# A change to a kernel

A Trainium2 kernel in raw Bass. Each change is traced through the code before it is run; then its result is given, and at the end why.

## The inputs

From the reference program:

~~~python
kernel_name = 'mk_flamingo_gated_d4_seqx_r8_41e615'
~~~

The reference program's inputs, by name, type and shape:

~~~text
x: float32 [4, 256, 256]
ctx_1024: float32 [4, 256, 128]
fside_BxSx2_0: float32 [4, 256, 2]
fside_BxS2xS2_0: float32 [4, 256, 256]
g_xattn: float32 [4]
g_ffn: float32 [4]
L0_xattn_in_proj_w: float32 [256, 128]
L0_xattn_conv_w: float32 [256, 4]
L0_xattn_conv_b: float32 [256]
L0_xattn_x_proj_w: float32 [40, 256]
L0_xattn_dt_proj_w: float32 [256, 8]
L0_xattn_dt_proj_b: float32 [256]
L0_xattn_A_log: float32 [256, 16]
L0_xattn_D: float32 [256]
L0_ffn_A: float32 [8, 64, 256]
L0_ffn_B: float32 [8, 256, 64]
L0_ffn_Wr: float32 [8, 256]
L0_ffn_br: float32 [8]
L1_xattn_Wq: float32 [256, 2048]
L1_xattn_Wk: float32 [128, 2048]
L1_xattn_Wv: float32 [128, 2048]
L1_xattn_Wo: float32 [2048, 256]
L1_xattn_gq: float32 [128]
L1_xattn_gk: float32 [128]
L1_ffn_w_gate: float32 [1024, 256]
L1_ffn_w_up: float32 [1024, 256]
L1_ffn_w_down: float32 [256, 1024]
L2_xattn_Wq: float32 [256, 256]
L2_xattn_Wkv: float32 [128, 512]
L2_xattn_Wout: float32 [256, 256]
L2_xattn_bout: float32 [256]
L2_ffn_gate_w: float32 [8, 256]
L2_ffn_w_up: float32 [8, 1024, 256]
L2_ffn_w_down: float32 [8, 256, 512]
L3_ffn_gate_w: float32 [256, 768]
L3_ffn_up_w: float32 [256, 768]
L3_ffn_down_w: float32 [768, 256]
L3_ffn_gate_scale: float32 [768]
L3_ffn_up_scale: float32 [768]
L3_ffn_down_scale: float32 [256]
~~~

## The kernel

This version passes the check below. Parts that the changes do not touch are left out, as marked.

~~~python
from contextlib import ExitStack
import numpy as np
import concourse.bass as bass
from concourse import mybir
ALU = mybir.AluOpType
ACT = mybir.ActivationFunctionType
AX = mybir.AxisListType
F32 = mybir.dt.float32
BF16 = mybir.dt.bfloat16
F16 = mybir.dt.float16
P = 128
NB, SEQ, DM = 4, 256, 256
NT = NB * SEQ // P
NTOK = NB * SEQ
DC = DM // P
CTX = 128
HALF = 512
# ... lines 18 to 29 left out
class Core:
    def __init__(self, nc, ctx, dram):
        self.nc, self.dram = nc, dram
        sb = lambda name, shape, dt=F32: ctx.enter_context(nc.sbuf_tensor(name, shape, dt))
        self.X = sb("X", [P, NT, DM])
        self.xn = sb("xn", [P, NT, DM])
        self.xnT = sb("xnT", [P, DC, NTOK])
        self.stats = sb("stats", [P, NT, 6])
        self.meanvar = sb("meanvar", [P, NT, 2])
        self.rstd = sb("rstd", [P, NT])
# ... lines 40 to 44 left out
        self.bank = ctx.enter_context(nc.psum_tensor("bank", [P, 8, HALF], F32))
        self.past = []
        self.xn_rows, self.x_rows = (nc.dram_tensor(n, [NTOK + P, DM], F32).ap() for n in ("moe_xn_rows", "moe_x_rows"))
        self.dump_zero = nc.alloc_semaphore(name="dump_zero")
        self.blank = sb("blank", [P, DM])
    def hold_ternary(self, ctx):
        sb = lambda name, shape, dt=F32: ctx.enter_context(self.nc.sbuf_tensor(name, shape, dt))
# ... lines 52 to 54 left out
        sb = lambda name, shape, dt=F32: ctx.enter_context(self.nc.sbuf_tensor(name, shape, dt))
# ... lines 56 to 65 left out
        sb = lambda name, shape, dt=F32: ctx.enter_context(self.nc.sbuf_tensor(name, shape, dt))
        self.wup, self.wdn = sb("wup", [P, 8, DC * 2 * HALF]), sb("wdn", [P, 8, HALF // P * DM])
    def hold_rounded(self, ctx):
        sb = lambda name, shape, dt=F32: ctx.enter_context(self.nc.sbuf_tensor(name, shape, dt))
# ... lines 70 to 77 left out
class Stage:
    def __init__(self, core, name):
        self.core, self.nc, self.name = core, core.nc, name
# ... lines 81 to 95 left out
    def sb(self, name, shape, dt=F32):
        return self.stack.enter_context(self.nc.sbuf_tensor(f"{self.name}_{name}", shape, dt))
# ... lines 98 to 100 left out
    def look_ahead(self):
        self.ahead_stats, self.ahead_aggr, self.ahead_root = (self.sem(n) for n in ("ahead_stats", "ahead_aggr", "ahead_root"))
    def ahead_stats_of(self, dve, tiles):
        c = self.core
        for t in tiles:
            dve.bn_stats(c.stats[:, t, :], c.X[:, t, :]).then_inc(self.ahead_stats, 1)
    def ahead_aggr_of(self, dve, tiles):
        c = self.core
        for t in tiles:
            dve.wait_ge(self.ahead_stats, t + 1)
            dve.bn_aggr(c.meanvar[:, t, :], c.stats[:, t, :]).then_inc(self.ahead_aggr, 1)
    def ahead_roots(self, act):
        c = self.core
        for h in range(2):
            cols = slice(h * NT // 2, (h + 1) * NT // 2)
            act.wait_ge(self.ahead_aggr, (h + 1) * NT // 2)
            act.activation(c.rstd[:, cols], c.meanvar[:, cols, 1], ACT.Sqrt, bias=c.eps[:, 0:1]).then_inc(self.ahead_root, 1)
    def ahead_reciprocal(self, dve, h):
        cols = slice(h * NT // 2, (h + 1) * NT // 2)
        dve.wait_ge(self.ahead_root, h + 1)
        dve.reciprocal(self.core.rstd[:, cols], self.core.rstd[:, cols])
    def normalise_vector(self, dve):
        c = self.core
        for t in range(NT):
            dve.tensor_scalar(c.xn[:, t, :], c.X[:, t, :], c.meanvar[:, t, 0:1], c.rstd[:, t:t + 1],
                              ALU.subtract, ALU.mult).then_inc(self.xn_ready, 1)
    def norm_vector(self, dve, complete=None):
# ... lines 128 to 137 left out
        for h, tiles in enumerate(halves):
# ... lines 139 to 142 left out
            for t in tiles:
                dve.tensor_scalar(c.xn[:, t, :], c.X[:, t, :], c.meanvar[:, t, 0:1], c.rstd[:, t:t + 1],
                                  ALU.subtract, ALU.mult).then_inc(self.xn_ready, 1)
# ... lines 146 to 153 left out
    def norm_root_half(self, act, h):
# ... lines 155 to 157 left out
        act.activation(c.rstd[:, cols], c.meanvar[:, cols, 1], ACT.Sqrt, bias=c.eps[:, 0:1]).then_inc(self.root_done, 1)
# ... lines 159 to 161 left out
    def norm_bring(self, act):
        c = self.core
        for h in range(2):
            act.wait_ge(self.turned, 4 * (h + 1))
            for k in range(DC):
                act.copy(c.xnT[:, k, h * HALF:(h + 1) * HALF], c.bank[:, 2 * k + h, :]).then_inc(self.xnT_ready, 1)
    def norm_scalar(self, act):
        self.norm_root(act)
        self.norm_bring(act)
# ... lines 171 to 179 left out
def stage_ssm(core):
    nc, d = core.nc, core.dram
    NS, TAPS, DR = 16, 4, 8
    CC = 2
    XR = 2 * NS + DR
# ... lines 185 to 193 stand in the diff
        starts = np.cumsum((0,) + widths).tolist()
        conv_w, conv_b, dt_b, skip, a_log, w_x = (chan[:, :, a:a + w] for a, w in zip(starts, widths))
        raw_gates = s.sb("raw_gates", [P, 8])
        a_neg = s.sb("a_neg", [P, CC, NS])
        w_dt2, w_xT = s.sb("w_dt2", [DR, CC * P]), s.sb("w_xT", [DR, CC * P])
# ... lines 199 to 205 stand in the diff
        b_row = s.sb("b_row", [P, NROW, NTOK])
        drive = s.sb("drive", [P, NDRIVE, NTOK])
# ... lines 208 to 224 stand in the diff
        gate = core.gates[:, 0:1]
# ... lines 226 to 238 stand in the diff
            @block.sync
            def _(sp):
                sp.dma_start(w_in[:, :], d["l0x_in"]).then_inc(S["in_s"], 16)
# ... lines 242 to 250 left out
                for rows in (core.xn_rows, core.x_rows):
                    sp.dma_start(rows[NTOK:NTOK + P, :], core.blank[:, :]).then_inc(core.dump_zero, 16)
                sp.wait_ge(S["rows_ready"], 1)
                sp.dma_start(b_spill, x_rows[0:NS, :]).then_inc(S["b_spilled"], 16)
# ... lines 255 to 268 stand in the diff
                                         ctxT[:, h * HALF:(h + 1) * HALF], start=True, stop=True)
                    last.then_inc(S["in_done"], 1)
                def steps_in(o, k):
                    for h in range(2):
                        last = pe.matmul(bank[:, DT_BANK[o] + h, :], w_c[:, k, o * P:(o + 1) * P],
                                         u[:, k, h * HALF:(h + 1) * HALF], start=k == 0, stop=k == CC - 1,
                                         skip_group_check=True)
                    if k == CC - 1:
                        last.then_inc(S["dt_done"], 1)
                pe.wait_ge(S["blank_set"], 1)
                keep_busy(5)
                pe.wait_ge(S["in_s"], 2 * 16)
                for k in range(CC):
# ... lines 282 to 299 left out
                for h in range(2):
                    for k in range(CC):
                        last = pe.matmul(bank[0:2 * NS, 2 + h, :], w_x[:, k, 0:2 * NS], u[:, k, h * HALF:(h + 1) * HALF],
                                         start=k == 0, stop=k == CC - 1, skip_group_check=True)
                last.then_inc(S["rows_done"], 1)
                pe.wait_ge(S["diag_ready"], CC)
                def skip_term(r):
                    for t in (2 * r, 2 * r + 1):
                        for k in range(CC):
                            at = t % 2 * DM + k * P
                            pe.matmul(bank[:, 4 + r, at:at + P], u[:, k, t * P:(t + 1) * P], skip_diag[:, k, :],
                                      start=t % 2 == 0 and k == 0, stop=False, skip_group_check=True)
                skip_term(0)
                skip_term(1)
                pe.wait_ge(S["rows_ready"], 1)
                for t in range(NT):
# ... lines 316 to 337 stand in the diff
                    last.then_inc(S["turned_round"], 1)
# ... lines 339 to 350 stand in the diff
                    act.wait_ge(S["in_done"], k + 1)
                    act.activation(two(conv[:, k, :]), bank[:, 2 * k:2 * k + 2, :], ACT.Identity,
                                   scale=conv_w[:, k, TAPS - 1:TAPS]).then_inc(S["tapped"], 1)
                def input_of(k):
                    act.wait_ge(S["conv_done"], k + 1)
                    act.activation(u[:, k, :], conv[:, k, :], ACT.Silu, bias=conv_b[:, k, :]).then_inc(S["u_ready"], 1)
                act.preload_act_table_set("silu_and_others")
                act.wait_ge(S["w_s"], 2 * 16)
                for k in range(CC):
                    tap(k)
                act.wait_ge(S["x_turned"], 1)
                act.copy(w_xT[:, :], bank[0:DR, 4, 0:CC * P]).then_inc(S["w_xT_ready"], 1)
                act.wait_ge(S["chained"], 1)
                act.copy(w_c[:, :, :], bank[:, 5, :].rearrange("p (k n) -> p k n", k=CC)).then_inc(S["w_c_ready"], 1)
                input_of(0)
# ... lines 366 to 403 stand in the diff
                    if n == 0:
                        act.wait_ge(S["delta_ready"], k + 1)
                    if i >= 2:
                        act.wait_ge(S["scanned"], i - 1)
                    act.activation(batches(bank[:, h, :])[:, :, 1:SEQ], batches(delta[:, k, h * HALF:(h + 1) * HALF])[:, :, 1:SEQ],
                                   ACT.Exp, scale=a_neg[:, k, n:n + 1]).then_inc(S["decay_ready"], 1)
                def weigh(n, r):
                    act.wait_ge(S["turned_round"], place[n, r] + 1)
                    await_count(act, S["gathered"], 4 * n + r - NSEEN + 1)
                    if (n, r) == (0, 0):
                        act.wait_ge(S["c_ready"], 1)
                    for j in range(2):
                        last = act.activation(seen[:, (4 * n + r) % NSEEN, j * DM:(j + 1) * DM],
# ... lines 417 to 443 stand in the diff
                pool.wait_ge(S["w_s"], 2 * 16)
                pool.wait_ge(S["ident_s"], 16)
# ... lines 446 to 474 stand in the diff
                def chain(ins):
                    steps[0] += 1
                    ins.then_inc(S["step"], 1)
# ... lines 478 to 484 stand in the diff
                    raw = bank[:, 2 * k:2 * k + 2, :].rearrange("p h (b n) -> p (h b) n", b=2)
                    for back in range(1, TAPS):
                        j = TAPS - 1 - back
                        late = out[:, :, back:SEQ]
                        ins = dve.scalar_tensor_tensor(late, raw[:, :, 0:SEQ - back], conv_w[:, k, j:j + 1], late, ALU.mult, ALU.add)
# ... lines 490 to 494 left out
                    dve.bn_stats(core.stats[:, t, :], core.X[:, t, :]).then_inc(s.stats_done, 1)
                for t in range(NT):
                    dve.wait_ge(s.stats_done, t + 1)
# ... lines 498 to 530 stand in the diff
                    dve.tensor_tensor_scan(state[:, n % 2, k, half], bank[:, h, :], drive[:, m % NDRIVE, half], 0.0,
                                           ALU.mult, ALU.add).then_inc(S["scanned"], 1)
                def weigh(n, r):
                    dve.wait_ge(S["turned_round"], place[n, r] + 1)
                    await_count(dve, S["gathered"], 4 * n + r - NSEEN + 1)
                    if n == 0:
                        dve.wait_ge(S["c_ready"], 1)
                    dve.tensor_tensor(two(seen[:, (4 * n + r) % NSEEN, :]), two(bank[:, ring((n, r)), :]),
                                      c_cols[:, n, 2 * r:2 * r + 2].unsqueeze(2).to_broadcast([P, 2, DM]), ALU.mult
                                      ).then_inc(S["dve_emptied"], 1)
                for n in range(NS):
                    for i in range(4 * n, 4 * n + 4):
# ... lines 543 to 556 stand in the diff
    chain(dve.tensor_tensor(rank, rank, rank8, ALU.mult))
    chain(dve.tensor_reduce(top, rank, AX.X, ALU.max))
    chain(dve.tensor_tensor(hot, rank, wide(top), ALU.is_equal))
def stage_lora_moe(core):
    nc, d = core.nc, core.dram
    NE, RANK = 8, 64
    ER = NE * RANK
    JC = ER // P
    with core.stage("lora") as s:
        wA, wB, wR = s.sb("wA", [P, DC, ER]), s.sb("wB", [P, JC, DM]), s.sb("wR", [P, DC, 32])
        bias, rank8 = s.sb("bias", [P, NE]), s.sb("rank8", [P, NE])
        lg, e8, rank, hot = (s.sb(n, [P, NT, NE]) for n in ("lg", "e8", "rank", "hot"))
        m1, emax, top, total, coef = (s.sb(n, [P, NT]) for n in ("m1", "emax", "top", "total", "coef"))
# ... lines 570 to 572 left out
        NW = DC * BIT_FF
        raw = [s.sb("raw0", [P, NW]), s.sb("raw1", [P, NW]), core.raw_in]
# ... lines 575 to 579 left out
        sums, sums_out = s.sem("sums"), s.sem("sums_out")
        loaded, padded, l_summed, l_brought, logits, shifted, exps, chained = (s.sem(n) for n in (
            "loaded", "padded", "l_summed", "l_brought", "logits", "shifted", "exps", "chained"))
        core.vo_in = s.sem("vo_in")
# ... lines 584 to 588 left out
        bank = core.bank
        lgp = bank[:, 4, 0:2 * P].rearrange("p (h j r) -> p j h r", h=2, j=4)[:, :, :, 0:NE]
        gate = core.gates[:, 4:5]
        with nc.Block() as block:
# ... lines 593 to 612 left out
            def _(pe):
# ... lines 614 to 628 left out
                def turn(t):
                    pe.wait_ge(masked, t + 1)
                    if t >= 2:
                        pe.wait_ge(hT_ready, t - 1)
                    for j in range(JC):
                        last = pe.transpose(bank[:, 2 + t % 2, j * P:(j + 1) * P], hm[:, t % 2, j * P:(j + 1) * P],
                                            core.ident[:, :])
                    last.then_inc(h_turned, 1)
# ... lines 637 to 649 left out
                for t in range(NT):
# ... lines 651 to 658 left out
                    if t == 3:
                        pe.wait_ge(sums, 3)
# ... lines 661 to 663 left out
            def _(act):
                junk = core.wvo[:, :, :].rearrange("p h n -> p (h n)")
                wk_flat, ctxT_flat = core.wk_half[:, 0, :, :].rearrange("p h n -> p (h n)"), core.ctxT_half[:, 0, :]
                def weigh(src, kind, k):
                    cols = slice(k * NTOK, (k + 1) * NTOK)
                    act.wait_ge(sizes_clear, 1)
                    await_count(act, weighed, (0, 2, 3)[kind] + k)
                    act.activation(junk[:, cols], src[:, cols], ACT.Square, scale=2.0 ** -20,
                                   accum_out=sizes[:, 4 * kind + k:4 * kind + k + 1]).then_inc(weighed, 1)
# ... lines 673 to 679 stand in the diff
                act.activation(e8[:, :, :], lg[:, :, :], ACT.Exp).then_inc(exps, 1)
                for t in range(NT):
                    act.wait_ge(h_turned, t + 1)
                    if t >= 2:
                        act.wait_ge(out_done, t - 1)
                    act.copy(hmT[:, t % 2, :, :], bank[:, 2 + t % 2, :]).then_inc(hT_ready, 1)
                    if t == 1:
                        act.wait_ge(half_in[0], 16)
                        weigh(core.wk_in, 0, 0)
                    if t == 2:
                        weigh(core.wk_in, 0, 1)
# ... lines 691 to 700 left out
                    if t == 6:
                        act.wait_ge(sized, 1)
                        act.activation(core.half_power[:, :], size[:, :], ACT.Sqrt, scale=2.0 ** 40).then_inc(rooted, 1)
# ... lines 704 to 714 left out
            def _(dve):
                links = [0]
                def chain(ins):
# ... lines 718 to 724 stand in the diff
                dve.wait_ge(logits, 1)
                chain(dve.tensor_tensor(lg[:, :, :].rearrange("p (j h) e -> p j h e", h=2), lgp,
                                        bias[:, :].unsqueeze(1).unsqueeze(1).to_broadcast([P, NT // 2, 2, NE]), ALU.add))
                chain(dve.tensor_reduce(m1[:, :], lg[:, :, :], AX.X, ALU.max))
                dve.tensor_tensor(lg[:, :, :], lg[:, :, :], wide(m1[:, :]), ALU.subtract).then_inc(shifted, 1)
# ... lines 730 to 732 left out
                one_hot_max(dve, s, chain, e8[:, :, :], emax[:, :], mid(rank8[:, :]), rank[:, :, :], top[:, :], hot[:, :, :])
# ... lines 734 to 740 left out
                def half_scales():
                    power, scale = core.half_power[:, :], core.half_scale[:, :]
# ... lines 743 to 746 left out
                    dve.tensor_scalar(scale, scale, HALF_TOP, None, ALU.mult).then_inc(half_ready, 1)
# ... lines 748 to 785 left out
def stage_attention_16(core):
    nc, d = core.nc, core.dram
    NH, HD = 16, 128
# ... lines 789 to 792 left out
    with core.stage("a16") as s:
# ... lines 794 to 809 left out
        bias = s.sb("bias", [P, 2, 2])
# ... lines 811 to 821 left out
        S = {n: s.sem(n) for n in names}
        bank = core.bank
        gate = core.gates[:, 1:2]
# ... lines 825 to 835 left out
        with nc.Block() as block:
# ... lines 837 to 850 left out
            def _(pe):
# ... lines 852 to 956 left out
                def turn(n, j):
                    i = 2 * n + j
                    pe.wait_ge(S["p_ready"], i + 1)
                    await_count(pe, S["pT_ready"], i)
                    for kc in range(2):
                        for q in range(2):
                            last = pe.transpose(bank[:, 4, kc * SEQ + q * P:kc * SEQ + (q + 1) * P],
                                                prob[:, j, q, kc * P:(kc + 1) * P], core.ident[:, :])
                    last.then_inc(S["p_turned"], 1)
# ... lines 966 to 975 left out
                def out(n, m, j):
# ... lines 977 to 982 left out
                    for q in range(2):
                        for a, b in THREE:
                            last = pe.matmul(bank[:, j, q * DM:(q + 1) * DM], mix_half[:, a, j, q * P:(q + 1) * P],
                                             vo_half[b][:, bass.ds(n - NH * m, 1), :].rearrange("p h n -> p (h n)"),
                                             start=first and q == 0 and (a, b) == THREE[0], stop=final and (a, b) == THREE[-1],
                                             skip_group_check=True)
                    last.then_inc(S["out_done"], 1)
                def keep_busy(n):
                    for _ in range(n):
                        pe.matmul(bank[:, 0, :], wk[:, 0, 0, :], ctxT[:, 0, 0:HALF], start=True, stop=True)
# ... lines 993 to 1043 left out
            def _(act):
# ... lines 1045 to 1115 left out
                def exps(n, p, j):
# ... lines 1117 to 1121 left out
                    for q in range(2):
                        last = act.activation(prob[:, j, q, :], bank[:, 2 + j, q * SEQ:(q + 1) * SEQ], ACT.Exp,
                                              scale=q_factor[:, p, 2 * j + q:2 * j + q + 1],
                                              bias=bias[:, j, q:q + 1], accum_out=total[:, j, q:q + 1])
# ... lines 1126 to 1213 left out
            def _(dve):
# ... lines 1215 to 1293 left out
                def top(n, j):
                    i = 2 * n + j
                    dve.wait_ge(S["s_done"], i + 1)
                    await_count(dve, S["exp_done"], i - 1)
                    dve.tensor_reduce(bias[:, j, :], bank[:, 2 + j, :].rearrange("p (q n) -> p q n", q=2), AX.X, ALU.max,
                                      negate=True).then_inc(S["top"], 1)
# ... lines 1300 to 1386 left out
def stage_bitnet(core):
# ... lines 1388 to 1392 left out
    NW = DC * FF
    with core.stage("bit") as s:
# ... lines 1395 to 1411 left out
        consts, step = s.sem("consts"), s.sem("step")
# ... lines 1413 to 1420 left out
        bank = core.bank
        gate = core.gates[:, 5:6]
        half_bf = lambda b: bank[:, b, :].bitcast(BF16)
        XQ_BANK = (5, 7)
        with nc.Block() as block:
# ... lines 1426 to 1430 left out
            def _(pe):
# ... lines 1432 to 1448 left out
                def turn(n):
                    pe.wait_ge(inter_ready, n + 1)
                    if n >= 1:
                        pe.wait_ge(interT_ready, n)
                    for j in range(4):
                        last = pe.transpose(bank[:, 2, j * P:(j + 1) * P], inter[:, n % 2, j * P:(j + 1) * P],
                                            core.ident[:, :])
                    last.then_inc(inter_turned, 1)
# ... lines 1457 to 1568 left out
            def _(dve):
                steps = [0]
                def chain(ins):
                    steps[0] += 1
                    ins.then_inc(step, 1)
                    dve.wait_ge(step, steps[0])
# ... lines 1575 to 1611 left out
                def butterflies(t):
                    dve.wait_ge(h_done, 2 * t + 2)
                    f0, f1 = fly[:, 0, :], fly[:, 1, :]
                    pair = lambda a, m: a.rearrange("p (a two b) -> p a two b", two=2, b=m * P)
# ... lines 1616 to 1642 left out
def stage_attention_32(core):
    nc, d = core.nc, core.dram
    NH, HD = 32, 8
# ... lines 1646 to 1654 left out
    SHIFT_ONE = 2.0 ** 13
    VW = HD + 1
    QUAD = 4
# ... lines 1658 to 1692 left out
        S = {n: s.sem(n) for n in names}
        placed = [s.sem(f"placed{k}") for k in range(NSH)]
        bank = core.bank
        half = lambda j: bank[:, j, :].bitcast(F16)
        gate = core.gates[:, 2:3]
# ... lines 1698 to 1740 left out
                def turn(t):
                    pe.wait_ge(S["lo_ready"], t + 1)
                    pe.wait_ge(S["hi_ready"], t + 1)
                    if t >= 2:
                        pe.wait_ge(S["q_stacked"], t - 1)
                        pe.wait_ge(S["k_stacked"], t - 1)
                    for k in range(2):
                        for u in range(NQ):
                            last = pe.transpose(half(4 + 2 * (t % 2) + k)[:, u * P:(u + 1) * P],
                                                slots[:, t % 2, k, QUAD * u:QUAD * (u + 1), :].rearrange("p h n -> p (h n)"),
                                                ident16[:, :])
                    last.then_inc(S["turned32"], 1)
                def keep_busy(n, into):
                    for _ in range(n):
                        pe.matmul(bank[:, into, :], k_stack[:, 0, 0:P], k_stack[:, 0, 0:HALF], start=True, stop=True)
# ... lines 1756 to 2000 left out
                def chain(ins):
                    steps[0] += 1
                    ins.then_inc(S["step"], 1)
                    dve.wait_ge(S["step"], steps[0])
# ... lines 2005 to 2030 left out
                dve.tensor_scalar(w_scale[:, :], w_scale[:, :], TOP, None, ALU.mult).then_inc(S["step"], 1)
                dve.tensor_scalar(power[:, :], power[:, :], 1.0 / TOP, None, ALU.mult).then_inc(S["step"], 1)
# ... lines 2033 to 2119 left out
def stage_moe(core):
    nc, d = core.nc, core.dram
    NE, FF = 8, 512
    JC = FF // P
# ... lines 2124 to 2132 left out
        lg, e8, rest, rank, hot, hot2, place = (s.sb(n, [P, NT, NE]) for n in (
            "lg", "e8", "rest", "rank", "hot", "hot2", "place"))
        m1, emax, esec, top, total = (s.sb(n, [P, NT]) for n in ("m1", "emax", "esec", "top", "total"))
        share = s.sb("share", [P, 2, NT])
        chosen = s.sb("chosen", [P, NT, NE], BF16)
        before, ones_h = s.sb("before", [P, P], BF16), s.sb("ones_h", [P, P], BF16)
# ... lines 2139 to 2165 left out
        xn_rows, x_rows = core.xn_rows, core.x_rows
# ... lines 2167 to 2172 left out
        core.x_back = [s.sem(f"x_back{h}") for h in range(2)]
        x_in = [s.sem(f"x_in{k}") for k in range(XBUF)]
        x_turned, xT_ready, up_done, silu_done, mixed, a_turned, aT_ready, down_done, y_ready = (s.sem(n) for n in (
            "x_turned", "xT_ready", "up_done", "silu_done", "mixed", "a_turned", "aT_ready", "down_done", "y_ready"))
        bank = core.bank
# ... lines 2178 to 2181 left out
        gate = core.gates[:, 6:7]
# ... lines 2183 to 2289 left out
                def keep_busy(n):
                    for _ in range(n):
                        pe.matmul(bank[:, 4, :], core.ident[:, :], core.xnT[:, 0, 0:HALF], start=True, stop=True)
# ... lines 2293 to 2404 left out
                def chain(ins):
                    links[0] += 1
                    ins.then_inc(chained, 1)
                    dve.wait_ge(chained, links[0])
# ... lines 2409 to 2520 left out
def stage_smooth_quant(core):
# ... lines 2522 to 2524 left out
    with core.stage("sq") as s:
# ... lines 2526 to 2548 left out
        w_in, c_in, step, shift_ready = s.sem("w_in"), s.sem("c_in"), s.sem("step"), s.sem("shift_ready")
        both = lambda n: [s.sem(f"{n}{r}") for r in range(2)]
        ratio, root, diag_s, row_s, diag_w, row_w, rowcopy_w = (both(n) for n in (
            "ratio", "root", "diag_s", "row_s", "diag_w", "row_w", "rowcopy_w"))
# ... lines 2553 to 2555 left out
        silu_done, a_ready, a_turned, times, added = (s.sem(n) for n in (
            "silu_done", "a_ready", "a_turned", "times", "added"))
        bank = core.bank
        gate = core.gates[:, 3:4]
# ... lines 2560 to 2566 left out
        with nc.Block() as block:
# ... lines 2568 to 2573 left out
            def _(pe):
                def keep_busy(n):
                    for _ in range(n):
                        pe.matmul(bank[:, 7, 0:2 * P], core.ones[:, :], core.ones[:, :].unsqueeze(1).to_broadcast([P, 2, P]),
                                  start=True, stop=True)
# ... lines 2579 to 2603 left out
                def quantised(r):
                    C = CHUNKS[r]
# ... lines 2606 to 2675 left out
            def _(dve):
                steps = [0]
                def chain(ins):
                    steps[0] += 1
                    ins.then_inc(step, 1)
                    dve.wait_ge(step, steps[0])
# ... lines 2682 to 2694 left out
                def quantised(r):
                    C = CHUNKS[r]
# ... lines 2697 to 2763 left out
def stage_fp8_ffn(core):
    nc, d = core.nc, core.dram
    FF = 768
    JC = FF // P
# ... lines 2768 to 2778 left out
        bank = core.bank
        split = lambda i, a: a[:, :].rearrange("p (c f) -> p c f", c=(DC, DC, JC)[i])
        w3 = [split(i, w) for i, w in enumerate(core.rounded_w)]
        gate = core.gates[:, 7:8]
# ... lines 2783 to 2879 left out
        core = Core(nc, ctx, dram)
# ... lines 2881 to 2970 left out
~~~

## The check

Each version is built for the chip and then run in the instruction-level simulator with its race detector on. The run must end, and the outputs must be finite and agree with the reference within bounds. A version can fail by a data race, a semaphore race, a deadlock, NaN or inf, wrong values, a read of memory that it has not written, or a refusal by the build. The simulator fills memory that was never written with NaN and refuses most reads of bytes that still belong to an earlier tile.

## Change 1, to the kernel above

~~~diff
--- before.py
+++ after.py
@@ -185,9 +185,11 @@
     NROW, NDRIVE, NSEEN = 4, 4, 4
     STEPS = CC * NS
     ROUNDS = NT // 2
-    Z_STEP = 8
+    BY_POOL = 5
+    LOG16 = 2.7725887
     LOG1P = (-0.22763299, 0.33254349, -0.49999199, 1.0)
     with core.stage("ssm") as s:
+        s.look_ahead()
         w_in, ctxT = s.sb("w_in", [P, CC * P]), s.sb("ctxT", [P, NTOK])
         widths = (TAPS, 1, 1, 1, NS, XR)
         chan = s.sb("chan", [P, CC, sum(widths)])
@@ -199,7 +201,7 @@
         w_c = s.sb("w_c", [P, CC, CC * P])
         skip_diag = s.sb("skip_diag", [P, CC, P])
         c_cols = s.sb("c_cols", [P, NS, NT])
-        sixteenth, log_var = s.sb("sixteenth", [P, 1]), s.sb("log_var", [P, NT])
+        mask_bias, log_var = s.sb("mask_bias", [P, CC, 1]), s.sb("log_var", [P, NT])
         conv = s.sb("conv", [P, CC, NTOK])
         u, delta, du, positive = (s.sb(n, [P, CC, NTOK]) for n in ("u", "delta", "du", "positive"))
         x_rows = s.sb("x_rows", [2 * NS, NTOK])
@@ -208,17 +210,17 @@
         state = s.sb("state", [P, 2, CC, NTOK])
         seen = s.sb("seen", [P, NSEEN, HALF])
         small, is_small = s.sb("small", [P, CC, NTOK]), s.sb("is_small", [P, CC, NTOK])
-        series = conv
+        series, sums = conv, conv
         z_turned = s.sb("z_turned", [P, NT // 2, HALF])
         gated = s.sb("gated", [P, NT // 2, HALF])
         b_spill = nc.dram_tensor("ssm_b_spill", [NS, NTOK], F32).ap()
         names = ("in_s", "w_s", "ident_s", "x_s", "gates_s", "set_up", "blank_set",
                  "in_done", "tapped", "conv_done", "u_ready", "x_turned", "w_xT_ready", "chained", "w_c_ready",
                  "rows_done", "rows_ready", "c_turned", "c_ready",
-                 "dt_done", "abs_done", "e_ready", "positive_ready", "small_known", "delta_ready", "soft", "a_exp",
-                 "a_ready", "step", "banks_zero", "diag_ready", "b_spilled", "logged", "root", "z_normal",
-                 "du_ready", "first_drive", "decay_ready", "drive_ready", "scanned", "turned_round", "act_emptied",
-                 "dve_emptied", "gathered", "gates_ready", "silu_z_done", "y_ready")
+                 "dt_done", "abs_done", "e_ready", "positive_ready", "small_known", "topped", "delta_ready", "soft", "a_exp",
+                 "a_ready", "step", "banks_zero", "diag_ready", "limits_ready", "b_spilled", "logged", "root", "z_normal",
+                 "first_du", "second_du", "decay_ready", "drive_ready", "scanned", "turned_round", "act_emptied",
+                 "dve_emptied", "gathered", "gates_ready", "silu_z_done", "sum_ready", "y_direct", "y_ready", "x_added", "x_closed")
         S = {n: s.sem(n) for n in names}
         b_in = [s.sem(f"b_in{r}") for r in range(NROW)]
         bank = core.bank
@@ -226,13 +228,13 @@
         DT_BANK = (0, 6)
         two = lambda a: a.rearrange("p (h n) -> p h n", h=2)
         batches = lambda a: a.rearrange("p (b n) -> p b n", n=SEQ)
-        rounds = []
-        for n in range(NS):
-            rounds += [(n, r) for r in range(ROUNDS)] + [(n, "z")] * (Z_STEP <= n < Z_STEP + ROUNDS)
+        LAST = NS - 1
+        rounds = [("z", r) for r in range(ROUNDS)] + [(n, r) for n in range(NS) for r in range(ROUNDS)]
         place = {q: i for i, q in enumerate(rounds)}
-        by_vector = lambda q: q[1] == 3 or q == (NS - 1, 2)
-        emptied = {q: sum(by_vector(o) == by_vector(q) for o in rounds[:place[q] + 1]) for q in rounds}
-        ring = lambda q: 2 + place[q] % 2
+        direct = ((LAST, 0), (LAST, 1))
+        by_vector = lambda q: q[0] != "z" and q[1] == 3
+        emptied = {q: sum(by_vector(o) == by_vector(q) for o in rounds[:place[q] + 1] if o not in direct) for q in rounds}
+        ring = lambda q: {(LAST, 2): 0, (LAST, 3): 1}.get(q, 3 - place[q] % 2)
         def await_emptied(engine, q):
             engine.wait_ge(S["dve_emptied" if by_vector(q) else "act_emptied"], emptied[q])
         with nc.Block() as block:
@@ -255,14 +257,13 @@
                 sp.wait_ge(S["b_spilled"], 16)
                 for n in range(NS):
                     if n >= NROW:
-                        sp.wait_ge(S["first_drive"], 1)
-                        sp.wait_ge(S["drive_ready"], CC * (n - NROW + 1) - 1)
+                        sp.wait_ge(S["drive_ready"], CC * (n - NROW + 1))
                     sp.dma_start(b_row[:, n % NROW, :], b_spill[n, :].partition_broadcast(P)).then_inc(b_in[n % NROW], 16)
             @block.tensor
             def _(pe):
-                def keep_busy(n):
+                def keep_busy(n, at=7):
                     for _ in range(n):
-                        pe.matmul(bank[:, 7, 0:DM], core.blank[:, 0:P], core.blank[:, :], start=True, stop=True)
+                        pe.matmul(bank[:, at, 0:DM], core.blank[:, 0:P], core.blank[:, :], start=True, stop=True)
                 def in_proj(k):
                     for h in range(2):
                         last = pe.matmul(bank[:, 2 * k + h, :], w_in[:, k * P:(k + 1) * P],
@@ -316,22 +317,18 @@
                     last = pe.transpose(bank[:, 2, t * 2 * NS:(t + 1) * 2 * NS], x_rows[:, t * P:(t + 1) * P],
                                         core.ident[0:2 * NS, 0:2 * NS])
                 last.then_inc(S["c_turned"], 1)
-                pe.wait_ge(S["positive_ready"], CC)
-                skip_term(2)
-                skip_term(3)
-                pe.wait_ge(S["c_ready"], 1)
                 def turn(q):
                     n, r = q
-                    if place[q] >= 2:
+                    if place[q] >= 2 and ring(q) >= 2:
                         await_emptied(pe, rounds[place[q] - 2])
-                    if r == "z":
+                    if n == "z":
                         pe.wait_ge(S["z_normal"], NT)
                     else:
                         pe.wait_ge(S["scanned"], 4 * n + 3 + r // 2)
                     for j in range(2):
                         for k in range(CC):
-                            if r == "z":
-                                src = core.xn[:, 2 * (n - Z_STEP) + k, j * P:(j + 1) * P]
+                            if n == "z":
+                                src = core.xn[:, 2 * r + k, j * P:(j + 1) * P]
                             else:
                                 src = state[:, n % 2, k, (2 * r + j) * P:(2 * r + j + 1) * P]
                             last = pe.transpose(bank[:, ring(q), j * DM + k * P:j * DM + (k + 1) * P], src, core.ident[:, :])
@@ -339,12 +336,25 @@
                 def gather(n, r):
                     await_emptied(pe, (n, r))
                     pe.matmul(bank[:, 4 + r, :], core.ident[:, :], seen[:, (4 * n + r) % NSEEN, :],
-                              start=False, stop=n == NS - 1, skip_group_check=True).then_inc(S["gathered"], 1)
-                for q, before in zip(rounds, [None] + rounds[:-1]):
+                              start=False, stop=n >= LAST - 1, skip_group_check=True).then_inc(S["gathered"], 1)
+                turn(("z", 0))
+                pe.wait_ge(S["positive_ready"], CC)
+                pe.wait_ge(S["small_known"], CC)
+                skip_term(2)
+                skip_term(3)
+                pe.wait_ge(S["c_ready"], 1)
+                for r in range(1, ROUNDS):
+                    turn(("z", r))
+                await_emptied(pe, ("z", 2))
+                keep_busy(8, ring((0, 0)))
+                for q, previous in zip(rounds[ROUNDS:-2], [None] + rounds[ROUNDS:-3]):
                     turn(q)
-                    if before is not None and before[1] != "z":
-                        gather(*before)
-                gather(*rounds[-1])
+                    if previous is not None and previous not in direct:
+                        gather(*previous)
+                turn((LAST, 2))
+                turn((LAST, 3))
+                gather(LAST, 2)
+                gather(LAST, 3)
             @block.scalar
             def _(act):
                 def tap(k):
@@ -366,38 +376,30 @@
                 input_of(1)
                 act.preload_act_table_set("natural_log_exp_and_others")
                 act.activation(a_neg[:, :, :], a_log[:, :, :], ACT.Exp).then_inc(S["a_exp"], 1)
-                def exponential(k):
-                    act.wait_ge(S["dt_done"], k + 1)
-                    act.activation(two(delta[:, k, :]), bank[:, DT_BANK[k]:DT_BANK[k] + 2, :], ACT.Abs, bias=dt_b[:, k, :]
-                                   ).then_inc(S["abs_done"], 1)
-                    act.wait_ge(S["abs_done"], k + 1)
-                    act.activation(small[:, k, :], delta[:, k, :], ACT.Exp, scale=-1.0).then_inc(S["e_ready"], 1)
-                def logarithm(k):
-                    act.wait_ge(S["e_ready"], k + 1)
-                    act.activation(delta[:, k, :], small[:, k, :], ACT.Ln, bias=1.0).then_inc(S["soft"], 1)
-                    act.activation(is_small[:, k, :], small[:, k, :], ACT.Relu, scale=-1.0, bias=sixteenth[:, 0:1]
-                                   ).then_inc(S["small_known"], 1)
-                def positive_part(k):
-                    act.activation(two(positive[:, k, :]), bank[:, DT_BANK[k]:DT_BANK[k] + 2, :], ACT.Relu,
-                                   bias=dt_b[:, k, :]).then_inc(S["positive_ready"], 1)
-                act.wait_ge(S["set_up"], 3)
-                for k in range(CC):
-                    exponential(k)
-                logarithm(0)
-                act.wait_ge(S["rows_done"], 1)
-                act.copy(two(x_rows[:, :]), bank[0:2 * NS, 2:4, :]).then_inc(S["rows_ready"], 1)
-                positive_part(0)
-                logarithm(1)
-                positive_part(1)
+                act.wait_ge(S["set_up"], 2)
                 act.wait_ge(s.aggr_done, NT)
                 act.activation(log_var[:, :], core.meanvar[:, :, 1], ACT.Ln, bias=core.eps[:, 0:1]).then_inc(S["logged"], 1)
                 act.wait_ge(S["logged"], 1)
                 act.activation(core.rstd[:, :], log_var[:, :], ACT.Exp, scale=-0.5).then_inc(S["root"], 1)
+                def soft_parts(k):
+                    raw = bank[:, DT_BANK[k]:DT_BANK[k] + 2, :]
+                    act.wait_ge(S["dt_done"], k + 1)
+                    act.activation(two(delta[:, k, :]), raw, ACT.Abs, bias=dt_b[:, k, :]).then_inc(S["abs_done"], 1)
+                    act.wait_ge(S["abs_done"], k + 1)
+                    act.activation(small[:, k, :], delta[:, k, :], ACT.Exp, scale=-1.0).then_inc(S["e_ready"], 1)
+                    act.wait_ge(S["e_ready"], k + 1)
+                    act.activation(delta[:, k, :], small[:, k, :], ACT.Ln, bias=1.0).then_inc(S["soft"], 1)
+                    act.activation(two(positive[:, k, :]), raw, ACT.Relu, bias=dt_b[:, k, :]).then_inc(S["positive_ready"], 1)
+                    act.wait_ge(S["limits_ready"], 1)
+                    act.activation(two(is_small[:, k, :]), raw, ACT.Relu, scale=-1.0, bias=mask_bias[:, k, :]
+                                   ).then_inc(S["small_known"], 1)
+                soft_parts(0)
+                act.wait_ge(S["rows_done"], 1)
+                act.copy(two(x_rows[:, :]), bank[0:2 * NS, 2:4, :]).then_inc(S["rows_ready"], 1)
+                soft_parts(1)
                 act.wait_ge(S["c_turned"], 1)
                 act.copy(c_cols[:, :, :], bank[:, 2, 0:NT * 2 * NS].rearrange("p (t n) -> p n t", t=NT)[:, NS:2 * NS, :]
                          ).then_inc(S["c_ready"], 1)
-                act.wait_ge(S["a_ready"], 1)
-                act.wait_ge(S["banks_zero"], 1)
                 def decay(i):
                     m, h = i // 2, i % 2
                     n, k = m // CC, m % CC
@@ -417,27 +419,32 @@
                                               bank[:, ring((n, r)), j * DM:(j + 1) * DM], ACT.Copy,
                                               scale=c_cols[:, n, 2 * r + j:2 * r + j + 1])
                     last.then_inc(S["act_emptied"], 1)
-                def bring_z(n):
-                    act.wait_ge(S["turned_round"], place[n, "z"] + 1)
-                    act.copy(z_turned[:, n - Z_STEP, :], bank[:, ring((n, "z")), :]).then_inc(S["act_emptied"], 1)
+                act.wait_ge(S["banks_zero"], 1)
                 decay(0)
+                decay(1)
+                for r in range(ROUNDS):
+                    act.wait_ge(S["turned_round"], place["z", r] + 1)
+                    act.copy(z_turned[:, r, :], bank[:, ring(("z", r)), :]).then_inc(S["act_emptied"], 1)
                 for n in range(NS):
                     for r in range(3):
-                        decay(4 * n + r + 1)
+                        if 4 * n + r >= 1:
+                            decay(4 * n + r + 1)
                         if n >= 1:
                             weigh(n - 1, r)
-                    if n + 1 < NS:
+                    if n < LAST:
                         decay(4 * n + 4)
-                    if n >= 1 and (n - 1, "z") in place:
-                        bring_z(n - 1)
                 for r in range(2):
-                    weigh(NS - 1, r)
+                    act.wait_ge(S["gathered"], ROUNDS * (LAST - 1) + r + 1)
+                    act.copy(sums[:, r, 0:HALF], bank[:, 4 + r, :]).then_inc(S["sum_ready"], 1)
+                weigh(LAST, 2)
                 act.preload_act_table_set("silu_and_others")
                 act.wait_ge(S["gates_s"], 3 * 16)
                 act.activation(core.gates[:, :], raw_gates[:, :], ACT.Tanh).then_inc(S["gates_ready"], 1)
-                act.wait_ge(S["act_emptied"], emptied[NS - 1, 1])
                 for r in range(ROUNDS):
+                    act.wait_ge(S["act_emptied"], emptied["z", r])
                     act.activation(z_turned[:, r, :], z_turned[:, r, :], ACT.Silu).then_inc(S["silu_z_done"], 1)
+                act.preload_act_table_set("sqrt_and_others")
+                s.ahead_roots(act)
             @block.gpsimd
             def _(pool):
                 pool.memset(core.blank[:, :], 0.0).then_inc(S["blank_set"], 1)
@@ -446,29 +453,35 @@
                 for k in range(CC):
                     pool.tensor_scalar(skip_diag[:, k, :], core.ident[:, :], skip[:, k, :], None, ALU.mult
                                        ).then_inc(S["diag_ready"], 1)
-                pool.wait_ge(S["du_ready"], 1)
+                pool.tensor_scalar(mask_bias[:, :, :], dt_b, -1.0, -LOG16, ALU.mult, ALU.add).then_inc(S["limits_ready"], 1)
+                pool.wait_ge(S["root"], 1)
+                for t in range(BY_POOL, NT):
+                    pool.tensor_scalar(core.xn[:, t, :], core.X[:, t, :], core.meanvar[:, t, 0:1], core.rstd[:, t:t + 1],
+                                       ALU.subtract, ALU.mult).then_inc(S["z_normal"], 1)
+                def top(k):
+                    pool.wait_ge(S["soft"], k + 1)
+                    pool.wait_ge(S["positive_ready"], k + 1)
+                    pool.tensor_tensor(delta[:, k, :], positive[:, k, :], delta[:, k, :], ALU.add).then_inc(S["topped"], 1)
+                top(0)
+                pool.wait_ge(S["delta_ready"], 1)
+                pool.tensor_tensor(du[:, 0, :], delta[:, 0, :], u[:, 0, :], ALU.mult).then_inc(S["first_du"], 1)
+                top(1)
                 def drives(m):
                     n, k = m // CC, m % CC
-                    if k == 0 or m == 1:
+                    if k == 0:
                         pool.wait_ge(b_in[n % NROW], 16 * (n // NROW + 1))
+                    if m < CC:
+                        pool.wait_ge(S[("first_du", "second_du")[m]], 1)
                     if m >= NDRIVE:
                         pool.wait_ge(S["scanned"], 2 * (m - NDRIVE) + 2)
                     pool.tensor_tensor(drive[:, m % NDRIVE, :], du[:, k, :], b_row[:, n % NROW, :], ALU.mult
                                        ).then_inc(S["drive_ready"], 1)
-                def normal(t):
-                    pool.wait_ge(S["root"], 1)
-                    pool.tensor_scalar(core.xn[:, t, :], core.X[:, t, :], core.meanvar[:, t, 0:1], core.rstd[:, t:t + 1],
-                                       ALU.subtract, ALU.mult).then_inc(S["z_normal"], 1)
-                for m in range(1, STEPS):
-                    if m == CC:
-                        pool.wait_ge(S["first_drive"], 1)
+                for m in range(STEPS):
                     drives(m)
-                    if CC * (Z_STEP - 5) <= m < CC * (Z_STEP - 5) + NT:
-                        normal(m - CC * (Z_STEP - 5))
-                for r in range(ROUNDS):
+                for r in range(2):
                     pool.wait_ge(S["y_ready"], r + 1)
                     pair = core.X[:, 2 * r:2 * r + 2, :].rearrange("p t n -> p (t n)")
-                    pool.tensor_tensor(pair, pair, gated[:, r, :], ALU.add)
+                    pool.tensor_tensor(pair, pair, gated[:, r, :], ALU.add).then_inc(S["x_added"], 1)
             @block.vector
             def _(dve):
                 steps = [0]
@@ -478,7 +491,6 @@
                     dve.wait_ge(S["step"], steps[0])
                 dve.memset(core.ones[:, :], 1.0).then_inc(S["set_up"], 1)
                 dve.memset(core.eps[:, :], LN_EPS).then_inc(S["set_up"], 1)
-                dve.memset(sixteenth[:, :], 1.0 / 16).then_inc(S["set_up"], 1)
                 for k in range(CC):
                     dve.wait_ge(S["tapped"], k + 1)
                     out = conv[:, k, :].rearrange("p (b n) -> p b n", b=NB)
@@ -498,33 +510,29 @@
                     dve.bn_aggr(core.meanvar[:, t, :], core.stats[:, t, :]).then_inc(s.aggr_done, 1)
                 dve.wait_ge(S["a_exp"], 1)
                 dve.tensor_scalar(a_neg[:, :, :], a_neg[:, :, :], -1.0, None, ALU.mult).then_inc(S["a_ready"], 1)
+                dve.wait_ge(S["root"], 1)
+                for t in range(BY_POOL):
+                    dve.tensor_scalar(core.xn[:, t, :], core.X[:, t, :], core.meanvar[:, t, 0:1], core.rstd[:, t:t + 1],
+                                      ALU.subtract, ALU.mult).then_inc(S["z_normal"], 1)
                 for k in range(CC):
                     dve.wait_ge(S["e_ready"], k + 1)
                     chain(dve.tensor_scalar(series[:, k, :], small[:, k, :], LOG1P[0], None, ALU.mult))
                     for c in LOG1P[1:]:
                         chain(dve.scalar_tensor_tensor(series[:, k, :], series[:, k, :], c, small[:, k, :], ALU.add, ALU.mult))
                     dve.wait_ge(S["small_known"], k + 1)
-                    dve.wait_ge(S["soft"], k + 1)
-                    chain(dve.copy_predicated(delta[:, k, :], is_small[:, k, :].bitcast(mybir.dt.uint32), series[:, k, :]))
-                    dve.wait_ge(S["positive_ready"], k + 1)
-                    dve.tensor_tensor(delta[:, k, :], positive[:, k, :], delta[:, k, :], ALU.add).then_inc(S["delta_ready"], 1)
+                    dve.wait_ge(S["topped"], k + 1)
+                    dve.copy_predicated(delta[:, k, :], is_small[:, k, :].bitcast(mybir.dt.uint32), series[:, k, :]
+                                        ).then_inc(S["delta_ready"], 1)
                     if k == 0:
                         dve.memset(bank[:, 0:2, 0:HALF].rearrange("p h (b n) -> p h b n", n=SEQ)[:, :, :, 0:1], 0.0
                                    ).then_inc(S["banks_zero"], 1)
-                dve.wait_ge(S["delta_ready"], 1)
-                chain(dve.tensor_tensor(du[:, 0, :], delta[:, 0, :], u[:, 0, :], ALU.mult))
-                dve.wait_ge(b_in[0], 16)
-                dve.tensor_tensor(drive[:, 0, :], du[:, 0, :], b_row[:, 0, :], ALU.mult).then_inc(S["first_drive"], 1)
                 dve.wait_ge(S["delta_ready"], CC)
-                dve.tensor_tensor(du[:, 1, :], delta[:, 1, :], u[:, 1, :], ALU.mult).then_inc(S["du_ready"], 1)
+                dve.tensor_tensor(du[:, 1, :], delta[:, 1, :], u[:, 1, :], ALU.mult).then_inc(S["second_du"], 1)
                 def scan(i):
                     m, h = i // 2, i % 2
                     n, k = m // CC, m % CC
                     half = slice(h * HALF, (h + 1) * HALF)
-                    if m == 0:
-                        dve.wait_ge(S["first_drive"], 1)
-                    else:
-                        dve.wait_ge(S["drive_ready"], m)
+                    dve.wait_ge(S["drive_ready"], m + 1)
                     if n >= 2:
                         dve.wait_ge(S["turned_round"], place[n - 2, 2 * h + 1] + 1)
                     dve.wait_ge(S["decay_ready"], i + 1)
@@ -543,14 +551,42 @@
                         scan(i)
                     if n >= 1:
                         weigh(n - 1, 3)
-                weigh(NS - 1, 2)
-                weigh(NS - 1, 3)
+                def last_state(r):
+                    dve.wait_ge(S["turned_round"], place[LAST, r] + 1)
+                    dve.wait_ge(S["sum_ready"], r + 1)
+                    for j in range(2):
+                        part = slice(j * DM, (j + 1) * DM)
+                        last = dve.scalar_tensor_tensor(gated[:, r, part], bank[:, ring((LAST, r)), part],
+                                                        c_cols[:, LAST, 2 * r + j:2 * r + j + 1], sums[:, r, part],
+                                                        ALU.mult, ALU.add)
+                    last.then_inc(S["y_direct"], 1)
+                def close(r):
+                    dve.wait_ge(S["silu_z_done"], r + 1)
+                    if r < 2:
+                        dve.wait_ge(S["y_direct"], r + 1)
+                        y = gated[:, r, :]
+                    else:
+                        dve.wait_ge(S["gathered"], ROUNDS * LAST + r - 1)
+                        y = bank[:, 4 + r, :]
+                    dve.scalar_tensor_tensor(gated[:, r, :], y, gate, z_turned[:, r, :], ALU.mult, ALU.mult
+                                             ).then_inc(S["y_ready"], 1)
+                for r in range(2):
+                    last_state(r)
+                weigh(LAST, 3)
                 dve.wait_ge(S["gates_ready"], 1)
                 for r in range(ROUNDS):
-                    dve.wait_ge(S["silu_z_done"], r + 1)
-                    dve.wait_ge(S["gathered"], 4 * (NS - 1) + r + 1)
-                    dve.scalar_tensor_tensor(gated[:, r, :], bank[:, 4 + r, :], gate, z_turned[:, r, :], ALU.mult, ALU.mult
-                                             ).then_inc(S["y_ready"], 1)
+                    close(r)
+                for r in range(2, ROUNDS):
+                    dve.wait_ge(S["y_ready"], r + 1)
+                    pair = core.X[:, 2 * r:2 * r + 2, :].rearrange("p t n -> p (t n)")
+                    dve.tensor_tensor(pair, pair, gated[:, r, :], ALU.add).then_inc(S["x_closed"], 1)
+                for r in range(ROUNDS):
+                    dve.wait_ge(S["x_added"], r + 1) if r < 2 else dve.wait_ge(S["x_closed"], r - 1)
+                    s.ahead_stats_of(dve, range(2 * r, 2 * r + 2))
+                    if r % 2:
+                        s.ahead_aggr_of(dve, range(2 * r - 2, 2 * r + 2))
+                for h in range(2):
+                    s.ahead_reciprocal(dve, h)
 def one_hot_max(dve, s, chain, e, m, rank8, rank, top, hot):
     wide = lambda a: a.unsqueeze(2).to_broadcast([P, NT, 8])
     chain(dve.tensor_tensor(rank, e, wide(m), ALU.is_equal))
@@ -673,7 +709,7 @@
                 def high(halves, src, kind, k):
                     cols = slice(k * NTOK, (k + 1) * NTOK)
                     act.activation(halves[:, cols], src[:, cols], ACT.Copy, scale=core.half_scale[:, kind:kind + 1])
-                s.norm_scalar(act)
+                s.norm_bring(act)
                 act.wait_ge(l_summed, 1)
                 act.copy(l_rows[:, :], bank[:, 7, 0:SEQ]).then_inc(l_brought, 1)
                 act.wait_ge(shifted, 1)
@@ -718,7 +754,7 @@
                     links[0] += 1
                     ins.then_inc(chained, 1)
                     dve.wait_ge(chained, links[0])
-                s.norm_vector(dve)
+                s.normalise_vector(dve)
                 wide = lambda a: a.unsqueeze(2).to_broadcast([P, NT, NE])
                 mid = lambda a: a.unsqueeze(1).to_broadcast([P, NT, NE])
                 dve.wait_ge(loaded, 5 * 16)
~~~

### Trace

1. The hunks in order.
 - Constants: `Z_STEP` goes; `BY_POOL = 5` and `LOG16` come; `s.look_ahead()` adds three semaphores.
 - Buffers: `sixteenth` becomes `mask_bias` [P,2,1]; `sums` aliases `conv`.
 - Names: `first_drive` and `du_ready` go; `topped`, `limits_ready`, `first_du`, `second_du`, `sum_ready`, `y_direct`, `x_added`, `x_closed` come.
 - Rounds: four z rounds now lead; `ring` is 3 or 2, and 0 or 1 for (15,2) and (15,3).
 - SP: the b_row reuse wait.
 - PE: z turns first, `keep_busy(8, ring((0, 0)))`, no gather of (15,0) and (15,1).
 - ACT: softplus rewritten, `sums` copies, `ahead_roots`.
 - Pool: `mask_bias`, three xn tiles, `top`, du 0, all drives, two X adds.
 - DVE: five xn tiles, `last_state`, `close`, statistics ahead.
 - Lora: `norm_bring` and `normalise_vector` replace the full norm.

2. Removed names. The printed uses of `Z_STEP`, `sixteenth`, `first_drive` and `du_ready` all go. `set_up` now gets two increments, and ACT waits for 2.

3. Softplus values. Is the new mask equivalent? `mask_bias` is -dt_b - ln 16, so Relu(-raw + mask_bias) is positive exactly when x < -ln 16. There `positive` is 0 and exp(-|x|) < 1/16, so the series replaces the whole sum. For large positive x the Ln term is tiny beside x, so using Ln directly costs little. The pool operand `dt_b` is [P,2,1], like its output. ACT waits on `limits_ready`. The numbers hold.

4. Order on delta. ACT writes Abs (`abs_done`), Exp reads it (`e_ready`), Ln rewrites it (`soft`). Pool `top(k)` waits `soft` and `positive_ready`; DVE waits `topped` and `small_known`, then `copy_predicated` increments `delta_ready`. Pool's du 0 waits `delta_ready` 1, DVE's du 1 waits 2. Each access has its wait.

5. The removed `act.wait_ge(S["a_ready"], 1)`: may decay read a_neg before its negation? decay(0) waits `banks_zero` and `delta_ready`, which later DVE instructions increment, after several `chain` waits. The Trainium skill states that VectorE's queue is strict FIFO and that a following op starts only after the pipe empties, and the chained ops in between are each awaited. The negation precedes them; closed.

6. Banks 0, 1, 6, 7 at the start. ACT's last read of banks 0 and 1 for k=0 is is_small, and DVE clears column 0 after `small_known` 1. Skip terms 2 and 3 overwrite banks 6 and 7 after `pe.wait_ge(S["small_known"], CC)`, so the added third reader is covered.

7. Banks 2 and 3. The row projections lie there, and `rows_ready` releases both. C transposes take bank 2; z0 takes 3 - 0 = 3. z1 takes bank 2 only after `c_ready`. z2 awaits z0, z3 awaits z1. keep_busy writes bank 3 after `await_emptied(pe, ("z", 2))`, and (0,0), place 4, ring 3, follows on PE. ACT has already copied z2 out, so nothing is lost.

8. Emptied counts. ACT empties z0..z3 (1..4), then (0,0),(0,1),(0,2) = 5,6,7, through (14,2) = 4 + 45 = 49. Direct rounds are excluded, and (15,2) is 50. ACT's program does four copies, 45 weighs, then `weigh(LAST, 2)`: 50. DVE's (n,3) gives n+1, ending at 16. They match.

9. First trips for deadlock. ACT: root needs `aggr_done` 8, which DVE reaches after conv. DVE then waits root, while Pool has given `limits_ready` before its own root wait. z0 needs `z_normal` 8 = 5 + 3, all increments being required, so no alternative set meets it. ACT does decay(0), decay(1), then z copies. PE's z turns need no scan. Scans 0 and 1 need drive 0 and those decays; decay(2) then waits `delta_ready` 2 and scanned 1. PE's (0,0) waits scanned 3. Progress is free.

10. Middle trip n=7. scan 28 waits turned_round place(5,1)+1 = 4+21+1 = 26. weigh(7,0) waits gathered 28-4+1 = 25, the gather of (6,0), which last read slot 0. Drive m=14 waits scanned 22, covering both scans of m=10. b_row n=7 waits drive_ready 8, both drives of n=3. m odd relies on the even drive's `b_in` wait earlier on Pool. Every slot is released first.

11. End. Gathers run to (14,3) = 60, then (15,2) = 61 and (15,3) = 62. ACT's sums wait 57 and 58, after which banks 4 and 5 get no write. weigh(15,2) waits 59, which is (14,2); weigh(15,3) waits 60. `close(2)` waits 60+2-1 = 61 and `close(3)` 62. These read banks 6 and 7 after their last add. Flag `stop` at n=14 followed by another add has no effect on the bits: by the Trainium skill last_mm clears nothing.

12. Banks 0 and 1 reused for (15,2) and (15,3) without an emptied wait: can a decay value still be needed? `turn` waits scanned 4·15+3+1 = 64, all scans, hence all decays. Four 128-column transposes fill the 512 columns that weigh reads. Safe.

13. `last_state`. place(15,0) = 64 uses bank 3 and place(15,1) = 65 bank 2, each turned after the bank's previous round is emptied. The operands are one PSUM tensor, an SBUF scalar and SBUF `sums`: legal on VectorE. `conv` was last read as `series` before delta was finished, long before ACT's write. `close` for r<2 waits `y_direct`.

14. X and statistics. Pool adds pairs 0 and 1 after `y_ready` 1 and 2 and increments `x_added`; DVE adds 2 and 3 and waits `x_closed` 1 and 2. bn_stats count 1..8 in tile order, and aggr at r=1 covers 0..3, at r=3 4..7. Roots wait 4 and 8; reciprocals wait 1 and 2. ACT rewriting rstd follows the old reads through z_normal, the PE turns and turned_round.

15. Lora. Does normalise_vector read a stale rstd on the same engine? The reciprocal precedes the block's end, and the lora block is a new one. The former last Pool adds to X had no increment and lora's DVE read X across that boundary, so the boundary itself orders completions. Per-tile `xn_ready` increments are eight, in order; lines inside `norm_vector` and PE's turns are left out. The stage-call order is left out too; file order puts lora next.

16. Weighing. No fault was reached. The riskiest access is PE's write of banks 0 and 1 for the last state, closed by `pe.wait_ge(S["scanned"], 4 * n + 3 + r // 2)` at 64. Residual doubt lies in the unseen lora lines. The forecast is a pass.

Verdict before the run: it passes the check (chance of passing: 86 in 100).

### Result

The version passed the check. It also gave the right result on a Trainium2 chip.

## Why change 1 passed

A near version failed with a data race:

~~~text
PsumBankConflict: PSUM bank conflict (core 0): Activation WRITE(bank) and the earlier DVE WRITE(bank) both use PSUM bank 0, partitions 0-31, and nothing orders them: the earlier instruction is DVE instruction #36 and engine Activation is only synchronized with DVE instructions through #35.
Prior Instruction I-1251 : DVE Memset out=[dt.float32@bank_set:[[4096, 128], [256, 4]]] mode=Const constant=0  update:S[ssm_banks_zero]++1
[cut]
~~~

From that version to this one:

~~~diff
--- before.py
+++ after.py
@@ -234,5 +234,5 @@
         direct = ((LAST, 0), (LAST, 1))
         by_vector = lambda q: q[0] != "z" and q[1] == 3
-        emptied = {q: sum(by_vector(o) == by_vector(q) for o in rounds[:place[q] + 1]) for q in rounds if q not in direct}
+        emptied = {q: sum(by_vector(o) == by_vector(q) for o in rounds[:place[q] + 1] if o not in direct) for q in rounds}
         ring = lambda q: {(LAST, 2): 0, (LAST, 3): 1}.get(q, 3 - place[q] % 2)
         def await_emptied(engine, q):
@@ -420,4 +420,5 @@
                                               scale=c_cols[:, n, 2 * r + j:2 * r + j + 1])
                     last.then_inc(S["act_emptied"], 1)
+                act.wait_ge(S["banks_zero"], 1)
                 decay(0)
                 decay(1)
~~~

The change could most easily have broken at the first decay writes. DVE clears the batch-start columns of banks 0 and 1 with `dve.memset(bank[:, 0:2, 0:HALF]...)`, which increments `banks_zero`. `decay(0)` on ACT writes bank 0.

Inside `decay(0)`, the wait is `delta_ready` 1. That increment comes from `copy_predicated`, which DVE issues just before the memset, so it says nothing about the memset. Only `act.wait_ge(S["banks_zero"], 1)` before `decay(0)` orders the two.

The near version lacks that line. Its other difference, in `emptied`, cannot make this race: it only asks 52 instead of 50 of `act_emptied` before the gather of (15,2), a count that ACT never reaches, so it would have stopped PE there later. The message reports ACT synchronized with DVE only through #35, while the memset is #36. That #35 is `copy_predicated` is likely, since the message does not name it. The two writes touch different columns (`1:SEQ` against column 0 of each batch), but the message objects by bank and partitions.

The Trainium skill's PSUM page gives the same rule: two engines may not be on one bank and quadrant at once, disjoint columns included. This change removes the old `banks_zero` wait beside the `a_ready` wait and puts it back directly before `decay(0)`.

The trace in hindsight. The forecast was right, but the deciding pair was not examined. Step 6 follows the clearing only against ACT's earlier reads ("DVE clears column 0 after `small_known` 1"), and step 5 names `banks_zero` only for `a_neg`. Step 16 ranks the last-state turn first, where the near run failed at the first decay.

Step 5 is false in "a following op starts only after the pipe empties": the Trainium skill's VectorE page adds that an op that is not held starts earlier, and that the drain is no visibility fence. The pass leaves that argument unproved as worded, though the run accepted the order.

Steps 8, 10, 11, 12 and 13 recount correctly. Step 15 rested on left-out lines and an inferred block boundary; the result settles that doubt for this kernel.

To carry over. When softplus, clearing and first-use order are rearranged around a shared PSUM bank, check that the consumer's wait covers the clearing instruction itself: a semaphore incremented by the instruction issued just before it does not cover the clear, even where the columns differ.
